# A change to a kernel

A Trainium2 kernel in raw Bass. Each change is traced through the code before it is run; then its result is given, and at the end why.

## The inputs

The reference program's inputs, by name, type and shape:

~~~text
x: float32 [4, 512, 256]
ctx_1024: float32 [4, 1601, 256]
L0_xattn_gamma_media: float32 [256]
L0_xattn_beta_media: float32 [256]
L0_xattn_gamma_lat: float32 [256]
L0_xattn_beta_lat: float32 [256]
L0_xattn_Wq: float32 [256, 1024]
L0_xattn_bq: float32 [1024]
L0_xattn_Wkv: float32 [256, 2048]
L0_xattn_bkv: float32 [2048]
L0_xattn_Wo: float32 [1024, 256]
L0_xattn_bo: float32 [256]
L0_ffn_w_router: float32 [256, 8]
L0_ffn_w1: float32 [8, 256, 1024]
L0_ffn_w2: float32 [8, 1024, 256]
L0_ffn_bias: float32 [1, 1, 256]
L1_xattn_Wq: float32 [256, 256]
L1_xattn_Wk: float32 [256, 256]
L1_xattn_Wv: float32 [256, 256]
L1_ffn_W1: float32 [8, 256, 1024]
L1_ffn_b1: float32 [8, 1024]
L1_ffn_W2: float32 [8, 1024, 256]
L1_ffn_b2: float32 [8, 256]
L1_ffn_Wr: float32 [256, 8]
L1_ffn_br: float32 [8]
~~~

## The kernel

This version passes the check below. Parts that the changes do not touch are left out, as marked.

~~~python
import itertools
from contextlib import ExitStack
import concourse.bass as bass
from concourse import mybir
F32 = mybir.dt.float32
F16 = mybir.dt.float16
BF16 = mybir.dt.bfloat16
ALU = mybir.AluOpType
ACT = mybir.ActivationFunctionType
AX = mybir.AxisListType
P = 128
B, S, D = 4, 512, 256
M = 1601
KC = D // P
NT = B * S // P
ST = S // P
MT = -(-M // P)
MR = M - (MT - 1) * P
WS = 16.0
# ... lines 20 to 22 left out
JT0 = -(-J0 // P)
JR0 = J0 - (JT0 - 1) * P
INNER = H0 * DH0
# ... lines 26 to 30 left out
    def __init__(self, eng, sem, base=0, ):
        self.eng, self.sem, self.count, self.base = eng, sem, 0, base
# ... lines 33 to 47 left out
def attention0(nc, X, identf, io):
    KCH = chunks(J0)
    NK = len(KCH)
    NH = B * H0
    SCALE = DH0 ** -0.5 / (WS * WS)
    UNITS = [(j, j + 1) for j in range(0, JT0 - 1, 2)] + [(JT0 - 1,)]
# ... lines 54 to 59 stand in the diff
    def rows0(j):
        return rows(j, JT0, JR0)
    def uid(n, u):
        return n * U + u
    def tiles_of(q):
        return UNITS[q % U]
    def head_items(n):
        at = [[[] for _ in range(4)] for _ in range(U)]
        b, h = divmod(n, H0)
        if n + 1 < NH:
            m = n + 1
            for u, p, what in ((0, 0, ("Q", m)), (0, 1, ("K", m, 0)), (1, 0, ("K", m, 1)), (1, 1, ("M", m, 0, 0)),
                               (1, 2, ("M", m, 1, 0)), (2, 0, ("K", m, 2)), (2, 2, ("M", m, 2, 0)),
                               (2, 3, ("M", m, 3, 0)), (3, 0, ("M", m, 0, 1)), (3, 1, ("K", m, 3)),
                               (3, 2, ("M", m, 1, 1)), (4, 0, ("M", m, 2, 1)), (4, 1, ("K", m, 4)),
                               (4, 2, ("M", m, 3, 1)), (4, 3, ("M", m, 0, 2)), (5, 0, ("M", m, 1, 2)),
                               (5, 1, ("M", m, 2, 2)), (5, 2, ("M", m, 3, 2)), (5, 3, ("M", m, 0, 3)),
                               (6, 0, ("M", m, 1, 3)), (6, 1, ("M", m, 2, 3)), (6, 2, ("M", m, 3, 3)),
                               (6, 3, ("L", m))):
                at[u][p].append(what)
        g = n // 2 + 1
        if 2 * g < NH:
# ... lines 82 to 85 left out
            for i, (u, p) in enumerate(places):
                at[u][p].append(("V", g, first + i))
        if b + 1 < B and h in (H0 - 4, H0 - 3):
            order = [2, 3, 4, 5, 6] if h == H0 - 4 else [7, 8, 9, 0, 1]
            for (u, p), t in zip(((1, 2), (3, 3), (5, 0), (7, 2), (8, 0)), order):
                at[u][p].append(("T", b + 1, t))
        if n >= 1:
            at[3][2].append(("S", n - 1))
            at[4][1].append(("O", n - 1, 0))
# ... lines 95 to 116 stand in the diff
    FR = list(itertools.accumulate(N_DVE[w[0]] for w in ALL))
    TORD = {w: i for i, w in enumerate(w for w in ALL if w[0] == "T")}
    def after_act(what):
        return AH[IDX[what]]
    def after_dve(what):
        return FR[IDX[what]]
    def turned(b, group):
        return max(TORD[("T", b, 2 * group)], TORD[("T", b, 2 * group + 1)]) + 1
    PER_POOL = len(ON_POOL)
    PER_DVE = JT0 - PER_POOL
# ... lines 127 to 129 left out
    def low_pool(q):
        n, u = divmod(q, U)
        return n * PER_POOL + sum(1 for w in range(u + 1) for i in range(len(UNITS[w])) if (w, i) in ON_POOL)
    def added(q):
# ... lines 134 to 146 stand in the diff
    RSTD = {(0, "x"): 1, (0, "l"): 2, (0, "c"): 3}
    for b in range(1, B):
        RSTD[b, "x"], RSTD[b, "c"], RSTD[b, "l"] = 3 * b + 1, 3 * b + 2, 3 * b + 3
    NORM_AT = {(0, 0): [("xs", 0, 4)], (0, 1): [("xa", 0, 4)],
               (1, 0): [("cs", 0, 3)], (1, 1): [("cs", 3, 6)], (1, 2): [("cs", 6, 8)], (1, 3): [("cs", 8, 9)],
               (1, 7): [("cs", 9, 11)], (1, 8): [("cs", 11, 13)],
               (2, 0): [("ca", 0, 6)], (2, 1): [("ca", 6, 13)], (2, 7): [("ln", 0, 4)], (2, 8): [("ls", 0, 4)],
               (3, 0): [("la", 0, 4)], (3, 1): [("cn", 0, 3)], (3, 2): [("cn", 3, 6)], (3, 3): [("cn", 6, 8)],
               (3, 7): [("cn", 8, 11)], (3, 8): [("cn", 11, 13)], (4, 0): [("sn", 0, 4)]}
# ... lines 156 to 159 left out
    for n in range(NH):
        for u in range(U):
            if n // H0 + 1 < B and (n % H0, u) in BIAS_AT:
# ... lines 163 to 167 left out
    with ExitStack() as ctx:
        def sb(name, shape, dt):
            return ctx.enter_context(nc.sbuf_tensor("a_" + name, shape, dt))
        def pb(name, shape, dt=F32):
            return ctx.enter_context(nc.psum_tensor("a_" + name, shape, dt))
        used = []
        def sem(name):
            used.append(ctx.enter_context(nc.semaphore("a_" + name)))
            return used[-1]
        wqh, wql = sb("wqh", [P, KC, INNER], F16), sb("wql", [P, KC, INNER], F16)
        wkvh, wkvl = sb("wkvh", [P, KC, 2 * INNER], F16), sb("wkvl", [P, KC, 2 * INNER], F16)
        woh, wol = sb("woh", [P, H0, D], F16), sb("wol", [P, H0, D], F16)
# ... lines 180 to 212 left out
        stage_l = vl[:, :, :, :].rearrange("p a j n -> p (a j n)").bitcast(F32)
        wkv_f = stage_v[:, 0:4096].rearrange("p (k n) -> p k n", k=KC)
        wq_f = stage_l[:, 0:2048].rearrange("p (k n) -> p k n", k=KC)
        wo_f = pf[:, 0:2, :, :].rearrange("p a b s -> p (a b s)").rearrange("p (h n) -> p h n", h=H0)
# ... lines 217 to 222 stand in the diff
        s_wh = sem("wh")
# ... lines 224 to 229 stand in the diff
        s_it = sem("it")
        s_ah = sem("ah")
        s_fr = sem("fr")
        s_xl = sem("xl")
# ... lines 234 to 246 left out
        s_x = sem("x")
        def clear():
            with nc.Block(no_gpsimd_drain=True) as last:
                @last.gpsimd
                def _(g):
                    for one in used:
                        g.sem_clear(one)
        ctx.callback(clear)
        block = ctx.enter_context(nc.Block(no_gpsimd_drain=True))
        @block.sync
        def _(sp):
            def load_context(b):
                src = io["ctx_1024"][b, :, :]
# ... lines 260 to 272 stand in the diff
        @block.gpsimd
        def _(g):
            for t, v in ((mhalf, -0.5), (onef, 1.0), (four, 4.0), (mv, 0.0), (oneb, 1.0), (zcol, 0.0)):
                g.memset(t[:], v).then_inc(s_const, 1)
# ... lines 277 to 281 left out
            def rstds(b, which):
                lo, hi = (ST, ST + MT) if which == "c" else (0, ST)
                g.wait_ge(s_st, NORMED[b, {"x": "xa", "c": "ca", "l": "la"}[which]])
                g.tensor_scalar(ve[:, lo:hi], mv[:, lo:hi, 1], EPS, None, ALU.add).then_inc(s_pool, 1)
                pools[0] += 1
                g.wait_ge(s_pool, pools[0])
                g.tensor_tensor(rstd[:, lo:hi], ve[:, lo:hi], mhalf[:, lo:hi], ALU.pow).then_inc(s_rstd, 1)
            def add_to_x(t, src):
                if t in x_last:
                    g.wait_ge(s_x, x_last[t])
                g.tensor_tensor(X[:, t, :], X[:, t, :], src, ALU.add).then_inc(s_x, 1)
# ... lines 293 to 296 left out
            def item(what):
                if what[0] == "T":
# ... lines 299 to 302 left out
                    g.wait_ge(s_ah, after_act(what))
                    g.tensor_tensor(xtl[:, b % 2, k, c0:c0 + cn], tmp[:, o % 2, 0:cn], xth[:, b % 2, k, c0:c0 + cn],
                                    ALU.subtract).then_inc(s_xl, 1)
                elif what[0] == "O":
                    _, n, half = what
                    g.wait_ge(s_ah, after_act(what))
# ... lines 309 to 330 left out
                                minus[:, :].unsqueeze(1).broadcast_to([P, ST, P]),
                                mc[:, n % 2, :].unsqueeze(2).broadcast_to([P, ST, P]), ALU.mult).then_inc(s_mrow, 1)
            def low(q, i):
                r = rows0(tiles_of(q)[i])
                g.wait_ge(s_pH, q + 1)
                g.tensor_tensor(pl[0:r, q % RP, i, :], pf[0:r, q % RF, i, :], ph[0:r, q % RP, i, :],
                                ALU.subtract).then_inc(s_pG, 1)
            for which in ("x", "l", "c"):
                rstds(0, which)
            for what in OPEN:
                item(what)
            row(0)
            g.wait_ge(s_fr, after_dve(("B", 1)))
            for it in range(ST):
                output_bias(0, it)
            for n in range(NH):
                b, h = divmod(n, H0)
                for u in range(U):
                    q = uid(n, u)
                    if b + 1 < B and (h, u) in RSTD_AT:
                        rstds(b + 1, RSTD_AT[h, u])
                    if b + 1 < B and (h, u) in BIAS_AT:
# ... lines 353 to 364 left out
                            item(what)
            sum_lo(NH - 1)
            for what in CLOSE:
                item(what)
# ... lines 369 to 394 stand in the diff
                    act.wait_ge(s_it, i + 1)
                    act.activation(qh[:, n % 2, :], ps[:, :], ACT.Identity, bias=bq[:, h:h + 1]).then_inc(s_ah, 1)
                elif what[0] == "K":
                    _, n, c = what
# ... lines 399 to 401 left out
                    act.activation(kh[:, n % 2, c0:c0 + cn], ps[:, 0:cn], ACT.Identity,
                                   bias=bkv[:, h:h + 1]).then_inc(s_ah, 1)
                elif what[0] == "V":
# ... lines 405 to 407 left out
                    act.activation(vh[0:r, g % 2, j, :], ps[0:r, 0:2 * DH0], ACT.Copy).then_inc(s_ah, 1)
                elif what[0] == "T":
# ... lines 410 to 415 left out
                    act.activation(xth[:, b % 2, k, c0:c0 + cn], ps[:, 0:cn], ACT.Identity, bias=be[:, k:k + 1],
                                   scale=gg[:, k:k + 1]).then_inc(s_ah, 1)
                    if o >= 2:
                        act.wait_ge(s_xl, o - 1)
                    act.activation(tmp[:, o % 2, 0:cn], ps[:, 0:cn], ACT.Identity, bias=be[:, k:k + 1],
                                   scale=gg[:, k:k + 1]).then_inc(s_ah, 1)
                elif what[0] == "O":
                    _, n, half = what
                    act.wait_ge(s_it, i + 1)
                    act.wait_ge(s_fr, after_dve(("S", n)))
                    if n >= 1:
                        act.wait_ge(s_x, Y_ADDED[n - 1, half])
                    for w in range(2):
                        it = 2 * half + w
                        act.activation(yt[:, half, w, :], ps[:, w * D:(w + 1) * D], ACT.Identity, bias=zcol[:, 0:1],
                                       scale=rl[:, n % 2, it:it + 1]).then_inc(s_ah, 1)
            def sum_hi(n):
# ... lines 433 to 435 left out
                act.activation(sh[:, :], acc[:, n % 2, :], ACT.Copy).then_inc(s_sh, 1)
            def out_hi(n):
                act.wait_ge(s_pv, uid(n, U - 1) + 1)
                if n >= 1:
# ... lines 440 to 445 stand in the diff
            for n in range(NH):
                for u in range(U):
                    q = uid(n, u)
                    k, r = len(UNITS[u]), rows0(UNITS[u][-1])
# ... lines 450 to 462 left out
                    act.activation(pf[0:r, q % RF, 0:k, :], psS[q % 2][0:r, 0:k, :], ACT.Exp,
                                   scale=SCALE).then_inc(s_pF, 1)
# ... lines 465 to 468 left out
                    act.activation(ph[0:r, q % RP, 0:k, :], psS[q % 2][0:r, 0:k, :], ACT.Exp,
                                   scale=SCALE).then_inc(s_pH, 1)
# ... lines 471 to 476 left out
        @block.tensor
        def _(pe):
            def triple(out, hi, lo, xh_, xl_, first=True, last=True):
                pe.matmul(out, hi, xh_, start=first, stop=False)
# ... lines 481 to 495 stand in the diff
                    b, h = divmod(n, H0)
                    if h == 0:
                        pe.wait_ge(s_xl, turned(b, 0))
                    if n == 0:
# ... lines 500 to 504 left out
                elif what[0] == "K":
# ... lines 506 to 516 left out
                elif what[0] == "V":
# ... lines 518 to 525 left out
                    for k in range(KC):
                        cs = slice(j * P, j * P + r)
# ... lines 528 to 530 left out
                elif what[0] == "M":
                    _, n, it, c = what
                    c0, cn = KCH[c]
                    pe.wait_ge(s_ah, max(after_act(("Q", n)), after_act(("K", n, c))))
                    ins = pe.matmul(ps[:, 0:cn], qh[:, n % 2, it * P:(it + 1) * P], kh[:, n % 2, c0:c0 + cn],
                                    start=True, stop=True)
                elif what[0] == "L":
                    n = what[1]
                    c0, cn = KCH[-1]
                    pe.wait_ge(s_ah, max(after_act(("Q", n)), after_act(("K", n, NK - 1))))
# ... lines 541 to 550 left out
                elif what == ("B", 0):
                    pe.wait_ge(s_wo, 16)
# ... lines 553 to 555 left out
                elif what == ("B", 1):
                    pe.wait_ge(s_fr, after_dve(("B", 0)))
                    ins = pe.matmul(ps[:, 0:D], onef[0:1, :], brow[:, :], start=True, stop=True)
                elif what[0] == "T":
                    _, b, t = what
                    group, k = divmod(t, KC)
                    if group == 0:
                        pe.wait_ge(s_st, NORMED[b, "sn"])
                    else:
                        pe.wait_ge(s_st, NORMED[b, "cn", min(4 * group - 1, MT - 1)])
# ... lines 566 to 572 left out
                else:
# ... lines 574 to 576 left out
                    for w in range(2):
                        cs = slice((2 * half + w) * P, (2 * half + w + 1) * P)
                        ins = triple(ps[:, w * D:(w + 1) * D], oh[:, cs], ol[:, cs], woh[:, h, :], wol[:, h, :])
                ins.then_inc(s_it, 1)
            def score(n, u, i):
                q, p, j = uid(n, u), n % 2, UNITS[u][i]
                r = rows0(j)
                js = slice(j * P, j * P + r)
                if i == 0:
                    if q >= 2:
# ... lines 587 to 592 stand in the diff
                    pe.wait_ge(s_mrow, n + 1)
                ins = pe.matmul(ps, oneb[:, 0:r], mrow[:, p, :], start=False, stop=True)
                if i == len(UNITS[u]) - 1:
                    ins.then_inc(s_sP, 1)
            def value(q, i):
# ... lines 598 to 606 left out
                if n % 2 == 0:
                    pe.wait_ge(s_fr, after_dve(("V", g, j)))
# ... lines 609 to 640 left out
                item(what)
        @block.vector
        def _(v):
            def x_tile(b, u):
# ... lines 645 to 651 stand in the diff
                        if b >= 1:
                            v.wait_ge(s_it, max(IDX[("T", b - 1, 0)], IDX[("T", b - 1, 1)]) + 1)
                    elif kind == "cn":
                        v.wait_ge(s_rstd, RSTD[b, "c"])
                    elif kind == "sn":
                        v.wait_ge(s_rstd, RSTD[b, "l"])
                    elif kind in ("xa", "ca", "la", "ls"):
                        v.wait_ge(s_st, NORMED[b, {"xa": "xs", "ca": "cs", "la": "ls", "ls": "ln"}[kind]])
                for u in range(lo, hi):
                    r = rows(u, MT, MR) if kind[0] == "c" else P
                    if kind == "xs":
                        ins = v.bn_stats(st[:, u, :], x_tile(b, u))
                    elif kind == "ls":
                        ins = v.bn_stats(st[:, u, :], lat[:, u, :])
                    elif kind == "cs":
                        ins = v.bn_stats(st[0:r, ST + u, :], cx[0:r, u, :])
                    elif kind in ("xa", "la"):
                        ins = v.bn_aggr(mv[:, u, :], st[:, u, :])
                    elif kind == "ca":
                        ins = v.bn_aggr(mv[0:r, ST + u, :], st[0:r, ST + u, :])
                    elif kind == "ln":
                        ins = v.tensor_scalar(lat[:, u, :], x_tile(b, u), mv[:, u, 0:1], rstd[:, u:u + 1],
                                              ALU.subtract, ALU.mult)
                    elif kind == "sn":
                        ins = v.tensor_scalar(lat[:, u, :], lat[:, u, :], mv[:, u, 0:1], rstd[:, u:u + 1],
                                              ALU.subtract, ALU.mult)
                    else:
                        ins = v.tensor_scalar(cx[0:r, u, :], cx[0:r, u, :], mv[0:r, ST + u, 0:1],
                                              rstd[0:r, ST + u:ST + u + 1], ALU.subtract, ALU.mult)
                    ins.then_inc(s_st, 1)
            def whole(b, kind):
                norm(b, kind, 0, SIZE[kind])
            def split(i, lo, f, hi):
                v.wait_ge(s_wh, i + 1)
# ... lines 686 to 692 stand in the diff
                    v.wait_ge(s_ah, AH[i])
                    v.scalar_tensor_tensor(ql[:, n % 2, :], ps[:, :], bq[:, h:h + 1], qh[:, n % 2, :], ALU.add,
                                           ALU.subtract).then_inc(s_fr, 1)
                elif what[0] == "K":
# ... lines 697 to 699 left out
                    v.wait_ge(s_ah, AH[i])
                    v.scalar_tensor_tensor(kl[:, n % 2, c0:c0 + cn], ps[:, 0:cn], bkv[:, h:h + 1],
                                           kh[:, n % 2, c0:c0 + cn], ALU.add, ALU.subtract).then_inc(s_fr, 1)
                elif what[0] == "V":
                    _, g, j = what
                    r = rows0(j)
                    v.wait_ge(s_ah, AH[i])
                    v.tensor_tensor(vl[0:r, g % 2, j, :], ps[0:r, 0:2 * DH0], vh[0:r, g % 2, j, :],
                                    ALU.subtract).then_inc(s_fr, 1)
                elif what[0] == "M":
                    _, n, it, c = what
                    v.wait_ge(s_it, i + 1)
                    v.tensor_reduce(mx[:, n % 2, it, c:c + 1], ps[:, 0:KCH[c][1]], AX.X, ALU.max).then_inc(s_fr, 1)
                elif what[0] == "S":
                    v.wait_ge(s_it, i + 1)
                    v.reciprocal(rl[:, what[1] % 2, :], ps[:, 0:ST]).then_inc(s_fr, 1)
                elif what == ("B", 0):
                    v.wait_ge(s_it, i + 1)
                    v.tensor_copy(brow[:, :], ps[0:1, 0:D]).then_inc(s_fr, 1)
                elif what == ("B", 1):
                    v.wait_ge(s_it, i + 1)
                    v.tensor_copy(bb[:, :], ps[:, 0:D]).then_inc(s_fr, 1)
                elif what[0] == "L":
# ... lines 723 to 725 left out
                    v.tensor_reduce(mx[:, n % 2, :, NK - 1], ps[:, 0:ST * cn].rearrange("p (t n) -> p t n", n=cn),
                                    AX.X, ALU.max).then_inc(s_fr, 1)
            def maximum(n):
                v.wait_ge(s_fr, after_dve(("L", n)))
# ... lines 730 to 733 left out
                v.tensor_tensor(pl[0:r, q % RP, i, :], pf[0:r, q % RF, i, :], ph[0:r, q % RP, i, :],
                                ALU.subtract).then_inc(s_pL, 1)
            def out_lo(n):
                v.wait_ge(s_oH, n + 1)
# ... lines 738 to 755 stand in the diff
            maximum(0)
            for n in range(NH):
                b, h = divmod(n, H0)
                for u in range(U):
# ... lines 760 to 779 left out
def experts(nc, X, identf, io, layer, yd, out, pool_sems):
    E, F = 8, 1024
    FT = F // P
    T = B * S
# ... lines 784 to 786 left out
    NC = E * CAP // CH if layer == 0 else 2 * T // CH + E - 1
# ... lines 788 to 803 left out
    PH = PIECES // 2
    PS = KC * F // PH
# ... lines 806 to 808 left out
    with ExitStack() as ctx:
        tag = f"f{layer}_"
        def sb(name, shape, dt=F32):
            return ctx.enter_context(nc.sbuf_tensor(tag + name, shape, dt))
        def sem(name):
            return ctx.enter_context(nc.semaphore(tag + name))
# ... lines 815 to 861 left out
        lo, hi16 = sb("lo", [P, 2, NT]), sb("hi16", [P, 2, NT], F16)
# ... lines 863 to 878 left out
        s_wh = sem("wh")
# ... lines 880 to 889 left out
        s_cs = sem("cs")
# ... lines 891 to 897 left out
        s_hi = sem("hi")
        s_lo = sem("lo")
# ... lines 900 to 939 left out
        block = ctx.enter_context(nc.Block(no_gpsimd_drain=True))
# ... lines 941 to 975 left out
        def pe_chunk(pe, L, m, p, experts_of, c, splits, last=False):
# ... lines 977 to 992 left out
        def split_high(act, e, q):
            half, cs = q // PH, slice(q % PH * PS, (q % PH + 1) * PS)
# ... lines 995 to 997 left out
            act.activation(w, stage[:, half, cs], ACT.Copy, scale=WS).then_inc(s_wh, 1)
        def split_low(v, e, q):
            half, cs = q // PH, slice(q % PH * PS, (q % PH + 1) * PS)
            v.wait_ge(s_wh, e * PIECES + q + 1)
            w = [w16[:, bass.ds(e, 1), 2 * half + part, cs].rearrange("p a f -> p (a f)") for part in (0, 1)]
            v.scalar_tensor_tensor(w[1], stage[:, half, cs], WS, w[0], ALU.mult, ALU.subtract).then_inc(s_wl, 1)
        def act_turn(act, L, m, p):
            act.wait_ge(L.xP, m * 2 + p + 3)
            act.activation(xh[:, p, :, :].rearrange("p k t -> p (k t)"), psX[:, :], ACT.Copy).then_inc(L.xH, 1)
        def act_chunk(act, L, m, p, splits, last=False):
# ... lines 1008 to 1011 left out
            for f in range(FT):
# ... lines 1013 to 1017 left out
                act.activation(hh[:, PR[f], :], ps, GELU, bias=bs, scale=1.0 / WS).then_inc(L.hH, 1)
                act.wait_ge(L.hL, done(FT, n + dn, pf))
                act.activation(hf[:, PR[f], :], ps, GELU, bias=bs, scale=1.0 / WS).then_inc(L.hF, 1)
# ... lines 1021 to 1028 left out
        def dve_bias(v, L, m, p, e, wait=True):
# ... lines 1030 to 1036 left out
        def dve_chunk(v, L, m, p, take, splits, prepare, last=False):
# ... lines 1038 to 1054 left out
        def _(sp):
            sp.dma_start(wr[:, :, :], io[names[0]].rearrange("(k p) e -> p k e", p=P)).then_inc(s_small, 16)
            if layer:
                sp.dma_start(brb[:, :], io["L1_ffn_br"].rearrange("(a e) -> a e", a=1).to_broadcast([P, E])
                             ).then_inc(s_small, 16)
                sp.dma_start(b2[:, :], io["L1_ffn_b2"]).then_inc(s_small, 16)
                sp.dma_start(b1r[:, :], io["L1_ffn_b1"].rearrange("e (f p) -> (e f) p", p=P)).then_inc(s_small, 16)
# ... lines 1062 to 1079 left out
            if layer:
                sp.dma_start(xrow[T:T + CH, 0:D].rearrange("(t p) c -> p t c", p=P), xn[:, 0:IT, :]).then_inc(s_xst, 16)
# ... lines 1082 to 1093 left out
            if layer:
# ... lines 1095 to 1100 left out
                with sp.If(found > 0):
                    sp.dma_start(X[:, :, :], yd[0:T, :].rearrange("(t p) c -> p t c", p=P)).then_inc(s_fin, 16)
                    def load_rows(m, p, c):
                        sp.wait_ge(ties.xP, m * 2 + p + 1)
                        sp.dma_start(xb[:, p, :, :], xrow[bass.ds(c * CH, CH), :].rearrange("(u p) c -> p u c", p=P)
                                     ).then_inc(ties.xb[p], 16)
# ... lines 1107 to 1202 left out
        def _(act):
# ... lines 1204 to 1206 left out
            def normalize(q):
                act.wait_ge(s_shift, q + 1)
                act.nop(nofuse=True)
                for t in range(q * NT // 2, (q + 1) * NT // 2):
                    act.activation(xn[:, t, :], X[:, t, :], ACT.Identity, bias=shift[:, t:t + 1],
                                   scale=rstd[:, t:t + 1]).then_inc(s_nt, 1)
# ... lines 1213 to 1352 left out
        def _(v):
# ... lines 1354 to 1377 left out
            def turned_low(i):
                kk, q = i % KC, i // KC
                cs = slice(q * 512, q * 512 + 512)
# ... lines 1381 to 1529 left out
            for n in TAIL:
                dve_chunk(v, main, n // 2, n % 2, take_rows(n // 2, n % 2), False, prepare_main(n // 2, n % 2),
                          last=n == NC - 1)
            if layer:
# ... lines 1534 to 1536 left out
                def take_ties(e, c, p):
                    def take(n):
                        v.wait_ge(ties.yF, n + 2)
                        for it in range(IT):
                            t = (c * 2 + p) * IT + it
                            xs = X[:, bass.ds(t, 1), :].rearrange("p a c -> p (a c)")
# ... lines 1543 to 1563 left out
def attention1(nc, X, identf, io, xd):
    H, DH = 8, 32
# ... lines 1566 to 1571 left out
    SCALE = DH ** -0.5
# ... lines 1573 to 1576 left out
    NB = 3
# ... lines 1578 to 1580 left out
    WHOLE = U - 1
# ... lines 1582 to 1620 left out
    OPEN = [("W", 0), ("W", 1), ("W", 2)] + keys_and_values(0)
    OPEN[9:9] = queries(0)
    FIRST = [("M", 0, it, c) for it, c in MAXIMA] + [("L", 0), ("X", 0)]
    AT = [head_items(n) for n in range(NH)]
    CLOSE = [("F", NH - 1)]
    ALL = OPEN + FIRST + [w for at in AT for unit in at for place in unit for w in place] + CLOSE
    IDX = {w: i for i, w in enumerate(ALL)}
    N_ACT = {"W": 1, "T": 1, "K": 1, "V": 1, "N": 1, "Q": 1, "M": 0, "L": 0, "X": 0, "F": 0}
    AH = list(itertools.accumulate(N_ACT[w[0]] - (w[0] == "V" and w[2] == WHOLE) for w in ALL))
# ... lines 1630 to 1653 left out
    with ExitStack() as ctx:
        def sb(name, shape, dt=F32):
            return ctx.enter_context(nc.sbuf_tensor("c_" + name, shape, dt))
        def pb(name, shape):
            return ctx.enter_context(nc.psum_tensor("c_" + name, shape, F32))
        def sem(name):
            return ctx.enter_context(nc.semaphore("c_" + name))
# ... lines 1661 to 1683 left out
        psA = [pb(f"psA{i}", [P, 512]) for i in range(NB)]
        psS = [pb(f"psS{i}", [P, 2, S]) for i in range(2)]
# ... lines 1686 to 1688 left out
        s_one = sem("one")
        s_xin = [sem("xin0"), sem("xin1")]
        s_cx = [sem("cx0"), sem("cx1")]
# ... lines 1692 to 1694 left out
        s_it = sem("it")
        s_ah = sem("ah")
        s_fr = sem("fr")
# ... lines 1698 to 1707 left out
        s_x = sem("x")
        block = ctx.enter_context(nc.Block(no_gpsimd_drain=True))
# ... lines 1710 to 1712 left out
        def _(sp):
            for i, name in enumerate(names):
                sp.dma_start(wf[:, i, :, :], io[name].rearrange("(g p) c -> p g c", p=P)).then_inc(s_w, 16)
            sp.wait_ge(s_const, 2)
            sp.dma_start(oned.rearrange("(r m) -> r m", m=M), ones).then_inc(s_one, 16)
            def load_context(b, c):
                s = b * NK + c
                if s >= 2:
                    sp.wait_ge(s_it, last_turn(*divmod(s - 2, NK)) + 1)
                c0, cn = KCH[c]
                src = io["ctx_1024"][b, c0:c0 + cn, :]
                if cn == 512:
                    sp.dma_start(cx[:, s % 2, :, :], src.rearrange("(t p) c -> p t c", p=P)).then_inc(s_cx[s % 2], 16)
                else:
                    sp.dma_start(cx[0:cn, s % 2, 0, :], src).then_inc(s_cx[s % 2], 16)
            def stack(b):
                if b >= 2:
                    sp.wait_ge(s_sP, uid((b - 1) * H, 0))
                sp.wait_ge(s_fr, after_dve(("Q", b, G - 1)))
                for h in range(H):
                    g, r0 = h // HG, (h % HG) * DH
                    sp.wait_ge(s_fr, last_keys(b, g) + 1)
                    for piece, (k, q) in enumerate(((khs, qhs), (kls, qhs), (khs, qls))):
                        rs = slice(piece * DH, (piece + 1) * DH)
                        sp.dma_start(kst[rs, b % 2, h, :], k[r0:r0 + DH, g, :]).then_inc(s_stack[h], 16)
                        sp.dma_start(qst[rs, b % 2, h, :], q[r0:r0 + DH, g, :]).then_inc(s_stack[h], 16)
            def load_rows(b):
                src = xd[b * S:(b + 1) * S, :].rearrange("(t p) c -> p t c", p=P)
                sp.dma_start(X[:, b * ST:(b + 1) * ST, :], src).then_inc(s_xin[min(b, 1)], 16)
            for b in range(B):
                for c in range(0 if b == 0 else 2, NK):
                    load_context(b, c)
                    if (b, c) == (0, 0):
                        load_rows(0)
                    if (b, c) == (0, 1):
                        for bb in range(1, B):
                            load_rows(bb)
                        sp.wait_ge(s_one, 16)
                        sp.dma_start(kst[3 * DH:KR, :, :, :].rearrange("a s h m -> a (s h m)"),
                                     oned.rearrange("(a n) -> a n", a=1)).then_inc(s_one, 16)
                if b + 1 < B:
                    for c in range(2):
                        load_context(b + 1, c)
                stack(b)
        @block.gpsimd
        def _(g):
            def rstds(b):
                g.wait_ge(s_st, 3 * ST * b + NORMED["xa"])
                g.tensor_scalar(ve[:, :], mv[:, :, 1], EPS, None, ALU.add).then_inc(s_pool, 1)
                g.wait_ge(s_pool, b + 1 if b == 0 else b + 2)
                g.tensor_tensor(rstd[:, :], ve[:, :], mhalf[:, :], ALU.pow).then_inc(s_rstd, 1)
            for i, (t, val) in enumerate(((mhalf[:, :], -0.5), (ones, 1.0),
                                          (vst[:, :, :, :, 2 * DH:VC], WS), (vf[:, :, :, DH:2 * DH], 0.0),
                                          (vf[:, :, :, 2 * DH:VC], WS))):
                g.memset(t, val).then_inc(s_const, 1)
                g.wait_ge(s_const, i + 1)
            rstds(0)
            g.tensor_copy(ident[:, :], identf[:, :]).then_inc(s_pool, 1)
            def low(q, i):
                r = rows1(tiles_of(q)[i])
                g.wait_ge(s_pH, high(q))
                g.tensor_tensor(pl[0:r, q % RP, i, :], pf[0:r, q % RF, i, :], ph[0:r, q % RP, i, :],
                                ALU.subtract).then_inc(s_pG, 1)
            def lows(q):
                for i in range(len(tiles_of(q))):
                    if (q % U, i) not in ON_DVE and q % U != WHOLE:
                        low(q, i)
            def add_to_x(n):
                b, h = divmod(n, H)
                g.wait_ge(s_fr, after_dve(("F", n)))
                xs = X[:, b * ST:(b + 1) * ST, h * DH:(h + 1) * DH]
                g.tensor_tensor(xs, xs, yt[:, n % 2, :, :], ALU.add).then_inc(s_x, 1)
            for n in range(NH):
                b, h = divmod(n, H)
                for u in range(U):
                    q = uid(n, u)
                    if b + 1 < B and (h, u) == RSTD_AT:
                        rstds(b + 1)
                    if q >= 1:
                        lows(q - 1)
                    for place in AT[n][u]:
                        for what in place:
                            if what[0] == "F":
                                add_to_x(what[1])
            lows(NH * U - 1)
            add_to_x(NH - 1)
            g.wait_ge(s_x, NH)
        @block.scalar
        def _(act):
            def item(what):
# ... lines 1803 to 1807 left out
                if what[0] == "W":
                    act.activation(wth[:, what[1], :, :].rearrange("p k n -> p (k n)"), ps[:, :], ACT.Copy,
                                   scale=WS).then_inc(s_ah, 1)
# ... lines 1811 to 1816 left out
                elif what[0] == "K":
# ... lines 1818 to 1823 left out
                    act.activation(khs[:, gs, c0:c0 + cn],
                                   ps[:, 0:G // parts(c) * cn].rearrange("p (g n) -> p g n", n=cn), ACT.Copy,
                                   scale=1.0 / WS).then_inc(s_ah, 1)
                elif what[0] == "V":
                    _, b, u = what
                    j, k, r = UNITS[u][0], len(UNITS[u]), rows1(UNITS[u][-1])
                    act.activation(vst[0:r, b % 2, j:j + k, :, 0:DH],
                                   ps[0:r, 0:k * D].rearrange("p (t h d) -> p t h d", h=H, d=DH),
                                   ACT.Copy).then_inc(s_ah, 1)
                elif what[0] == "N":
                    act.activation(lth[:, what[2], :], ps[:, :], ACT.Copy).then_inc(s_ah, 1)
                elif what[0] == "Q":
# ... lines 1836 to 1839 left out
                    act.activation(qhs[:, g, :], ps[:, :], ACT.Copy, scale=1.0 / WS).then_inc(s_ah, 1)
            for what in OPEN:
                item(what)
            for n in range(NH):
                for u in range(U):
# ... lines 1845 to 1854 left out
                    if u == WHOLE:
                        if n >= 1:
                            act.wait_ge(s_pv, uid(n - 1, WHOLE) + 1)
                        act.activation(pw[:, :], psS[q % 2][0:r, 0, :], ACT.Exp, scale=SCALE).then_inc(s_pF, 1)
                    else:
                        act.activation(pf[0:r, q % RF, 0:k, :], psS[q % 2][0:r, 0:k, :], ACT.Exp,
                                       scale=SCALE).then_inc(s_pF, 1)
                    for what in places[1]:
                        item(what)
                    if u != WHOLE:
                        if q >= RP:
                            act.wait_ge(s_pv, q - RP + 1)
                        act.activation(ph[0:r, q % RP, 0:k, :], psS[q % 2][0:r, 0:k, :], ACT.Exp,
                                       scale=SCALE).then_inc(s_pH, 1)
# ... lines 1869 to 1871 left out
        def _(pe):
# ... lines 1873 to 1876 left out
            def item(what):
                i = IDX[what]
                ps = psA[i % NB]
                if i >= NB:
                    pe.wait_ge(s_fr, i - NB + 1)
# ... lines 1882 to 1886 left out
                elif what[0] == "T":
                    _, b, c, k = what
                    s = b * NK + c
                    pe.wait_ge(s_cx[s % 2], 16 * (s // 2 + 1))
# ... lines 1891 to 1897 left out
                elif what[0] == "K":
# ... lines 1899 to 1901 left out
                    pe.wait_ge(s_fr, max(last_turn(b, c) + 1, after_dve(("W", 2))))
# ... lines 1903 to 1923 left out
                elif what[0] == "Q":
                    _, b, g = what
                    pe.wait_ge(s_fr, max(after_dve(("N", b, KC - 1)), after_dve(("W", 2))))
# ... lines 1927 to 1956 left out
            def score(n, u, i):
# ... lines 1958 to 1960 left out
                if i == 0:
# ... lines 1962 to 1965 left out
                    if u == 0:
                        pe.wait_ge(s_fr, after_dve(("X", n)))
# ... lines 1968 to 1973 left out
            def value(q, i):
# ... lines 1975 to 1978 left out
                if u == WHOLE:
                    pe.wait_ge(s_pF, q + 1)
                    if h == 0:
                        pe.wait_ge(s_fr, after_dve(("V", b, u)))
# ... lines 1983 to 1989 left out
                if h == 0 and i == 0:
                    pe.wait_ge(s_fr, after_dve(("V", b, u)))
# ... lines 1992 to 2028 left out
        def _(v):
            def norm(b, kind, lo=0, hi=ST):
                if kind == "xa":
                    v.wait_ge(s_st, 3 * ST * b + NORMED["xs"])
                elif kind == "nx" and lo == 0:
                    v.wait_ge(s_rstd, b + 1)
                    if b >= 1:
                        v.wait_ge(s_it, max(IDX[("N", b - 1, k)] for k in range(KC)) + 1)
                if kind == "xs" and b < 2:
                    v.wait_ge(s_xin[b], 16 if b == 0 else 16 * (B - 1))
                for u in range(lo, hi):
                    if kind == "xs":
                        ins = v.bn_stats(st[:, u, :], X[:, b * ST + u, :])
                    elif kind == "xa":
                        ins = v.bn_aggr(mv[:, u, :], st[:, u, :])
                    else:
                        ins = v.tensor_scalar(xn[:, u, :], X[:, b * ST + u, :], mv[:, u, 0:1], rstd[:, u:u + 1],
                                              ALU.subtract, ALU.mult)
                    ins.then_inc(s_st, 1)
            def maximum(n):
                v.wait_ge(s_fr, after_dve(("L", n)))
                v.tensor_reduce(mc[:, n % 2, :], mx[:, n % 2, :, :], AX.X, ALU.max).then_inc(s_mc, 1)
            def item(what):
# ... lines 2052 to 2055 left out
                else:
                    v.wait_ge(s_ah, AH[i])
# ... lines 2058 to 2099 left out
                else:
# ... lines 2101 to 2106 left out
                    if n >= 2:
                        v.wait_ge(s_x, n - 1)
                    ins = v.tensor_tensor(yt[:, n % 2, :, :], both,
                                          rl[:, n % 2, :].unsqueeze(2).broadcast_to([P, ST, DH]), ALU.mult)
                ins.then_inc(s_fr, 1)
# ... lines 2112 to 2129 left out
            for n in range(NH):
                b, h = divmod(n, H)
                for u in range(U):
# ... lines 2133 to 2142 left out
                    if b + 1 < B and (h, u) in NORM_AT:
                        norm(b + 1, *NORM_AT[h, u])
# ... lines 2145 to 2148 left out
            for what in CLOSE:
                item(what)
def build(nc, io, out, phases):
    with ExitStack() as ctx:
# ... lines 2153 to 2168 stand in the diff
                g.wait_ge(s_id, 1)
                g.affine_select(out=identf[:, :], in_=identf[:, :], compare_op=ALU.not_equal, fill=1.0, base=0,
                                pattern=[[-1, P]], channel_multiplier=1).then_inc(s_id, 1)
                g.wait_ge(s_id, 2)
        if "A" in phases:
            attention0(nc, X, identf, io)
        if "B" in phases:
            experts(nc, X, identf, io, 0, sums[0], out, pool_sems[0])
        if "C" in phases:
            attention1(nc, X, identf, io, sums[0])
        if "D" in phases:
            experts(nc, X, identf, io, 1, sums[1], out, pool_sems[1])
PHASES = "ABCD"
_INS = ['x', 'ctx_1024', 'L0_xattn_gamma_media', 'L0_xattn_beta_media', 'L0_xattn_gamma_lat', 'L0_xattn_beta_lat',
        'L0_xattn_Wq', 'L0_xattn_bq', 'L0_xattn_Wkv', 'L0_xattn_bkv', 'L0_xattn_Wo', 'L0_xattn_bo',
        'L0_ffn_w_router', 'L0_ffn_w1', 'L0_ffn_w2', 'L0_ffn_bias', 'L1_xattn_Wq', 'L1_xattn_Wk', 'L1_xattn_Wv',
        'L1_ffn_W1', 'L1_ffn_b1', 'L1_ffn_W2', 'L1_ffn_b2', 'L1_ffn_Wr', 'L1_ffn_br']
def kernel(**inputs):
# ... lines 2187 to 2190 left out
    arrays, io = {}, {}
    for name in _INS:
        a = np.ascontiguousarray(inputs[name])
        arrays[f"in_{name}"] = a
        io[name] = nc.dram_tensor(f"in_{name}", a.shape, F32, kind="ExternalInput").ap()
# ... lines 2196 to 2199 left out
~~~

## The check

Each version is built for the chip and then run in the instruction-level simulator with its race detector on. The run must end, and the outputs must be finite and agree with the reference within bounds. A version can fail by a data race, a semaphore race, a deadlock, NaN or inf, wrong values, a read of memory that it has not written, or a refusal by the build. The simulator fills memory that was never written with NaN and refuses most reads of bytes that still belong to an earlier tile.

## Change 1, to the kernel above

~~~diff
--- before.py
+++ after.py
@@ -54,6 +54,7 @@
     U = len(UNITS)
     LAG, RF, RP = 2, 3, 4
     NB = 3
+    NOPEN = NB + 4
     TOP = U - 2
     SUM_AT = 2
     ON_POOL = {(4, 1), (5, 1), (6, 1)}
@@ -95,22 +96,25 @@
             at[5][1].append(("O", n - 1, 1))
         return at
     def opening():
-        out = [("T", 0, 0), ("T", 0, 1), ("T", 0, 2), ("T", 0, 3), ("Q", 0), ("K", 0, 0)]
-        v = 0
+        out = [("T", 0, 0), ("T", 0, 1), ("Q", 0), ("K", 0, 0), ("T", 0, 2), ("T", 0, 3)]
+        out += [("V", 0, j) for j in range(ST)]
         for c in range(1, NK):
             if c + 1 < NK:
                 out += [("T", 0, 2 * c + 2), ("T", 0, 2 * c + 3)]
             out.append(("K", 0, c))
             for it in range(ST):
-                out += [("M", 0, it, c - 1), ("V", 0, v)]
-                v += 1
-        out.insert(out.index(("M", 0, 0, 0)), ("B", 0))
-        return out + [("L", 0), ("B", 1), ("V", 0, v)]
+                out.append(("M", 0, it, c - 1))
+                if ST * c + it < JT0:
+                    out.append(("V", 0, ST * c + it))
+        out.insert(out.index(("M", 0, 0, 1)), ("B", 0))
+        return out + [("L", 0), ("B", 1)]
     OPEN = opening()
     AT = [head_items(n) for n in range(NH)]
     CLOSE = [("S", NH - 1), ("O", NH - 1, 0), ("O", NH - 1, 1)]
     ALL = OPEN + [w for at in AT for unit in at for place in unit for w in place] + CLOSE
     IDX = {w: i for i, w in enumerate(ALL)}
+    BANK = [i % NOPEN if i < len(OPEN) else i % NB for i in range(len(ALL))]
+    LAST = [max((j for j in range(max(0, i - 2 * NOPEN), i) if BANK[j] == BANK[i]), default=None) for i in range(len(ALL))]
     N_ACT = {"Q": 1, "K": 1, "V": 1, "T": 2, "O": 2, "M": 0, "L": 0, "S": 0, "B": 0}
     N_DVE = {"Q": 1, "K": 1, "V": 1, "T": 0, "O": 0, "M": 1, "L": 1, "S": 1, "B": 1}
     AH = list(itertools.accumulate(N_ACT[w[0]] for w in ALL))
@@ -134,13 +138,15 @@
         n, u = divmod(q, U)
         return n * (JT0 - 1) + (2 * u + 1 if u < U - 1 else JT0 - 1)
     SIZE = {"xs": ST, "xa": ST, "cs": MT, "ca": MT, "ln": ST, "ls": ST, "la": ST, "cn": MT, "sn": ST}
-    ORDER = [["xs", "xa", "ln", "ls", "la", "sn", "cs", "ca", "cn"]]
-    ORDER += [["xs", "xa", "cs", "ca", "ln", "ls", "la", "cn", "sn"]] * (B - 1)
+    CS1, CS2, CN1 = 4, 9, 4
+    ORDER = [[("xs", 0), ("xa", 0), ("ln", 0), ("ls", 0), ("la", 0), ("cs", 0, CS1), ("sn", 0), ("cs", CS1, CS2),
+              ("cs", CS2, MT), ("ca", 0), ("cn", 0, CN1), ("cn", CN1, MT)]]
+    ORDER += [[(k, 0) for k in ("xs", "xa", "cs", "ca", "ln", "ls", "la", "cn", "sn")]] * (B - 1)
     NORMED = {}
     steps = 0
     for b, order in enumerate(ORDER):
-        for kind in order:
-            for i in range(SIZE[kind]):
+        for kind, lo, *hi in order:
+            for i in range(lo, hi[0] if hi else SIZE[kind]):
                 steps += 1
                 NORMED[b, kind, i] = steps
             NORMED[b, kind] = steps
@@ -217,6 +223,7 @@
         psA = [pb(f"psA{i}", [P, 512]) for i in range(NB)]
         psS = [pb(f"psS{i}", [P, 2, S]) for i in range(2)]
         psO = pb("psO", [P, S])
+        banks = [one[:, :] for one in psA] + [one[:, i, :] for one in psS for i in range(2)]
         s_const = sem("const")
         s_small = sem("small")
         s_wk, s_wq, s_wv, s_wo = sem("wk"), sem("wq"), sem("wv"), sem("wo")
@@ -224,6 +231,7 @@
         s_wl = sem("wl")
         s_b16 = sem("b16")
         s_cx = sem("cx")
+        s_xin = [sem("xin0"), sem("xin1")]
         s_st = sem("st")
         s_pool = sem("pool")
         s_rstd = sem("rstd")
@@ -260,13 +268,24 @@
                 sp.dma_start(cx[:, 0:MT - 1, :],
                              src[0:(MT - 1) * P, :].rearrange("(t p) c -> p t c", p=P)).then_inc(s_cx, 16)
                 sp.dma_start(cx[0:MR, MT - 1, :], src[(MT - 1) * P:M, :]).then_inc(s_cx, 16)
+            def load_rows(b):
+                sp.dma_start(X[:, b * ST:(b + 1) * ST, :], io["x"][b, :, :].rearrange("(t p) c -> p t c", p=P)
+                             ).then_inc(s_xin[min(b, 1)], 16)
+            load_rows(0)
             load_context(0)
+            wkv_d = io["L0_xattn_Wkv"].rearrange("(k p) n -> p k n", p=P)
+            sp.dma_start(wq_f, io["L0_xattn_Wq"].rearrange("(k p) n -> p k n", p=P)).then_inc(s_wq, 16)
             for name, t, k in (("L0_xattn_gamma_media", gm, KC), ("L0_xattn_beta_media", bm, KC),
                                ("L0_xattn_gamma_lat", gl, KC), ("L0_xattn_beta_lat", bl, KC),
                                ("L0_xattn_bq", bq, H0), ("L0_xattn_bkv", bkv, 2 * H0)):
                 sp.dma_start(t[:, :], io[name].rearrange("(k p) -> p k", p=P),
                              allow_slow_non_contiguous=True).then_inc(s_small, 16)
             sp.dma_start(bo[:, :], io["L0_xattn_bo"].rearrange("(a n) -> a n", a=1)).then_inc(s_small, 16)
+            sp.dma_start(wkv_f[:, :, 0:INNER], wkv_d[:, :, 0:INNER]).then_inc(s_wk, 16)
+            sp.dma_start(wkv_f[:, :, INNER:], wkv_d[:, :, INNER:]).then_inc(s_wv, 16)
+            sp.dma_start(wo_f, io["L0_xattn_Wo"].rearrange("(h p) n -> p h n", p=P)).then_inc(s_wo, 16)
+            for b in range(1, B):
+                load_rows(b)
             for b in range(1, B):
                 sp.wait_ge(s_it, IDX[("T", b - 1, 9)] + 1)
                 load_context(b)
@@ -369,26 +388,16 @@
             g.wait_ge(s_x, xadds[0])
         @block.scalar
         def _(act):
-            act.wait_ge(s_cx, 32)
-            wkv_d = io["L0_xattn_Wkv"].rearrange("(k p) n -> p k n", p=P)
-            act.dma_start(wq_f, io["L0_xattn_Wq"].rearrange("(k p) n -> p k n", p=P)).then_inc(s_wq, 16)
-            act.dma_start(wkv_f[:, :, 0:INNER], wkv_d[:, :, 0:INNER]).then_inc(s_wk, 16)
-            act.dma_start(wkv_f[:, :, INNER:], wkv_d[:, :, INNER:]).then_inc(s_wv, 16)
-            act.dma_start(wo_f, io["L0_xattn_Wo"].rearrange("(h p) n -> p h n", p=P)).then_inc(s_wo, 16)
             act.wait_ge(s_wq, 16)
             act.activation(wqh[:, :, :], wq_f, ACT.Copy, scale=WS).then_inc(s_wh, 1)
             act.wait_ge(s_wk, 16)
             act.activation(wkvh[:, :, 0:INNER], wkv_f[:, :, 0:INNER], ACT.Copy, scale=WS).then_inc(s_wh, 1)
-            act.wait_ge(s_wv, 16)
-            act.activation(wkvh[:, :, INNER:], wkv_f[:, :, INNER:], ACT.Copy, scale=WS).then_inc(s_wh, 1)
-            act.wait_ge(s_wo, 16)
-            act.activation(woh[:, :, :], wo_f, ACT.Copy, scale=WS).then_inc(s_wh, 1)
             act.wait_ge(s_small, 16 * 7)
             act.wait_ge(s_const, 7)
             act.wait_ge(s_b16, 2)
             def item(what):
                 i = IDX[what]
-                ps = psA[i % NB]
+                ps = banks[BANK[i]]
                 if what[0] == "Q":
                     n = what[1]
                     h = n % H0
@@ -440,6 +449,12 @@
                     act.wait_ge(s_it, IDX[("O", n - 1, 1)] + 1)
                 act.activation(oh[:, :], psO[:, :], ACT.Copy, scale=1.0 / 64).then_inc(s_oH, 1)
             for what in OPEN:
+                if what == OPEN[2]:
+                    act.wait_ge(s_wv, 16)
+                    act.activation(wkvh[:, :, INNER:], wkv_f[:, :, INNER:], ACT.Copy, scale=WS).then_inc(s_wh, 1)
+                if what == ("V", 0, 0):
+                    act.wait_ge(s_wo, 16)
+                    act.activation(woh[:, :, :], wo_f, ACT.Copy, scale=WS).then_inc(s_wh, 1)
                 item(what)
             act.wait_ge(s_wl, 4)
             act.wait_ge(s_it, IDX[("B", 0)] + 1)
@@ -481,15 +496,16 @@
                 pe.matmul(out, hi, xl_, start=False, stop=False)
                 return pe.matmul(out, lo, xh_, start=False, stop=last)
             def free(i):
-                if i < NB:
+                last = LAST[i]
+                if last is None:
                     return
-                if ALL[i - NB][0] in "TO":
-                    pe.wait_ge(s_ah, AH[i - NB])
+                if ALL[last][0] in "TO":
+                    pe.wait_ge(s_ah, AH[last])
                 else:
-                    pe.wait_ge(s_fr, FR[i - NB])
+                    pe.wait_ge(s_fr, FR[last])
             def item(what):
                 i = IDX[what]
-                ps = psA[i % NB]
+                ps = banks[BANK[i]]
                 free(i)
                 if what[0] == "Q":
                     n = what[1]
@@ -587,6 +603,9 @@
                         pe.wait_ge(s_pH, q - 1)
                     if u == 0:
                         pe.wait_ge(s_fr, max(after_dve(("Q", n)), after_dve(("K", n, NK - 1))))
+                    if q < 2:
+                        pe.wait_ge(s_fr, FR[len(OPEN) - 1])
+                        pe.wait_ge(s_ah, AH[len(OPEN) - 1])
                 ps = psS[q % 2][0:r, i, :]
                 triple(ps, kh[:, p, js], kl[:, p, js], qh[:, p, :], ql[:, p, :], True, False)
                 if u == 0 and i == 0:
@@ -645,7 +664,9 @@
                 return X[:, b * ST + u, :]
             def norm(b, kind, lo, hi):
                 if lo == 0:
-                    if kind == "cs":
+                    if kind == "xs" and b < 2:
+                        v.wait_ge(s_xin[b], 16 if b == 0 else 16 * (B - 1))
+                    elif kind == "cs":
                         v.wait_ge(s_cx, 32 * (b + 1))
                     elif kind == "ln":
                         v.wait_ge(s_rstd, RSTD[b, "x"])
@@ -686,7 +707,7 @@
                 v.scalar_tensor_tensor(lo, f, WS, hi, ALU.mult, ALU.subtract).then_inc(s_wl, 1)
             def item(what):
                 i = IDX[what]
-                ps = psA[i % NB]
+                ps = banks[BANK[i]]
                 if what[0] == "Q":
                     n = what[1]
                     h = n % H0
@@ -738,18 +759,26 @@
                 v.scalar_tensor_tensor(ol[:, :], psO[:, :], 1.0 / 64, oh[:, :], ALU.mult,
                                        ALU.subtract).then_inc(s_oL, 1)
             v.wait_ge(s_const, 7)
-            for kind in ("xs", "xa", "ln", "ls", "la", "sn", "cs"):
+            for kind in ("xs", "xa", "ln", "ls", "la"):
                 whole(0, kind)
-            whole(0, "ca")
+            norm(0, "cs", 0, CS1)
+            whole(0, "sn")
             v.wait_ge(s_small, 16 * 7)
             v.tensor_scalar(bq[:, :], bq[:, :], WS, None, ALU.mult).then_inc(s_b16, 1)
             v.tensor_scalar(bkv[:, 0:H0], bkv[:, 0:H0], WS, None, ALU.mult).then_inc(s_b16, 1)
-            whole(0, "cn")
             split(0, wql[:, :, :], wq_f, wqh[:, :, :])
             split(1, wkvl[:, :, 0:INNER], wkv_f[:, :, 0:INNER], wkvh[:, :, 0:INNER])
-            split(2, wkvl[:, :, INNER:], wkv_f[:, :, INNER:], wkvh[:, :, INNER:])
+            norm(0, "cs", CS1, CS2)
             v.wait_ge(s_b16, 2)
             for what in OPEN:
+                if what == ("K", 0, 0):
+                    norm(0, "cs", CS2, MT)
+                    whole(0, "ca")
+                if what == ("T", 0, 2):
+                    split(2, wkvl[:, :, INNER:], wkv_f[:, :, INNER:], wkvh[:, :, INNER:])
+                    norm(0, "cn", 0, CN1)
+                if what == ("V", 0, 2):
+                    norm(0, "cn", CN1, MT)
                 if what == ("B", 0):
                     split(3, wol[:, :, :], wo_f, woh[:, :, :])
                 item(what)
@@ -2153,16 +2182,11 @@
         X = ctx.enter_context(nc.sbuf_tensor("X", [P, NT, D], F32))
         identf = ctx.enter_context(nc.sbuf_tensor("identf", [P, P], F32))
         s_id = ctx.enter_context(nc.semaphore("s_id"))
-        s_x = ctx.enter_context(nc.semaphore("s_x"))
         pool_sems = [([ctx.enter_context(nc.semaphore(f"f{l}_xb{p}")) for p in range(2)],
                       [ctx.enter_context(nc.semaphore(f"f{l}_ys{p}")) for p in range(2)],
                       ctx.enter_context(nc.semaphore(f"f{l}_bst"))) for l in range(2)]
         sums = [nc.dram_tensor(f"f{l}_sums", (B * S + 2 * P, D), F32, kind="Internal").ap() for l in range(2)]
         with nc.Block(no_gpsimd_drain=True) as block:
-            @block.sync
-            def _(sp):
-                sp.dma_start(X[:, :, :], io["x"].rearrange("b (t p) c -> p (b t) c", p=P)).then_inc(s_x, 16)
-                sp.wait_ge(s_x, 16)
             @block.gpsimd
             def _(g):
                 g.memset(identf[:, :], 0.0).then_inc(s_id, 1)
~~~

### Trace

1. The diff, hunk by hunk.
 - `NOPEN = NB + 4` = 7 is new.
 - `opening()` is reordered, and `BANK`/`LAST` are added.
 - `ORDER` for b = 0 is cut into pieces (`CS1, CS2, CN1 = 4, 9, 4`), which moves the `s_st` counts.
 - `banks` joins psA and psS; `s_xin` is new.
 - The SP queue now loads X and the four weights (`s_xin`, `s_wq`, `s_wk`, `s_wv`, `s_wo`).
 - ACT loses its DMAs and its `s_cx` wait; two weight copies move into its OPEN loop.
 - `ps = banks[BANK[i]]` on ACT, PE and DVE; `free` uses `LAST`; `score` gains waits for q < 2.
 - `norm` waits on `s_xin` for `"xs"`.
 - The DVE prologue is split: parts of cs, ca and cn and splits 2 and 3 sit inside its OPEN loop.
 - `build` loses its X load and `s_x`.

2. Sizes. The item lists use K chunks 0 to 4, T 0 to 9 and units 0 to 8, so NK = 5, U = 9, JT0 = 17, ST = 4 and MT = 13.

3. Does the new `opening()` still name every item once? V 0..3 come first. Then c = 1 gives 4..7, c = 2 gives 8..11, c = 3 gives 12..15, and c = 4 gives 16 only, by `ST * c + it < JT0`. T 0..9 all appear, and each group precedes its V tiles. `("M", 0, 0, 1)` exists in c = 2, so the insert works. The list is complete.

4. Do `banks` and `LAST` cover reuse? There are three psA banks and two psS tensors of two 512-column halves: 7 entries, each one 2 KiB bank. Inside OPEN, `LAST[i]` = i-7, and the first seven are None. For the first items after OPEN, BANK is i % 3, and the 14-item window holds every residue mod 7, so the most recent user is found. Later, `LAST[i]` = i-3. `free` waits for the final reader: ACT for T and O, DVE otherwise. Reuse is covered.

5. Could a score overwrite an OPEN item in psS? Unit q = 0 takes psS[0] and q = 1 takes psS[1]. Both wait `FR[len(OPEN) - 1]` and `AH[len(OPEN) - 1]`, the totals for OPEN. Closed.

6. X loading. `s_xin[0]` gets 16 from batch 0, and `s_xin[1]` gets 48 from three DMAs. DVE waits 16 at b = 0 and 16 * 3 = 48 at b = 1, the full count in both cases. Per the Trainium skill's DMA page only the full count means that all data landed, and 48 can be met only by all three. Batches 2 and 3 follow on the same DVE queue. Closed.

7. Do the `s_st` counts match DVE issue order? ORDER gives xs 4, xa 8, ln 12, ls 16, la 20, cs 0..3 24, sn 28, cs 4..8 33, cs 9..12 37, ca 50, cn 0..3 54, cn 4..12 63. DVE issues xs, xa, ln, ls, la, cs(0,4), sn, cs(4,9) before OPEN, reaching 33. It issues cs(9,13) and ca before `("K", 0, 0)`, cn(0,4) before `("T", 0, 2)` and cn(4,13) before `("V", 0, 2)`. The order agrees.

8. Weight copies. ACT raises `s_wh` to 1 and 2 before OPEN, to 3 before Q0 (`OPEN[2]`) and to 4 before V0. DVE split(0) and split(1) need 1 and 2. ACT waits `s_b16` 2 only after those copies, and DVE issues both `s_b16` increments before its splits. No cycle there.

9. Does anything that Q0 needs now lie behind Q0 on DVE? ca used to run before the whole OPEN loop; now it runs at K0, after Q0. The consumer of ca is on Pool: `for which in ("x", "l", "c"): rstds(0, which)`, followed by `for what in OPEN: item(what)`. No hunk touches these lines. `rstds(0, "c")` begins with `g.wait_ge(s_st, NORMED[0, "ca"])`, which is `s_st` >= 50.

10. Pool at that point. x and l pass: la reaches 20, `s_rstd` becomes 2, and sn may run. Then Pool stops at `s_st` >= 50. Its T items, which hold the printed `.then_inc(s_xl, 1)`, come later on the same queue. The Trainium skill's PSUM page describes the GpSimd queue as strict FIFO, so they cannot pass that wait. `s_xl` remains 0.

11. PE. T0 waits `NORMED[0, "sn"]` = 28, which DVE meets; T0 and T1 run, and ACT turns them. `tmp` blocks nothing yet: ACT waits on `s_xl` only from o >= 2. Next on PE is Q0: `if h == 0: pe.wait_ge(s_xl, turned(b, 0))`. In the new order TORD of T0 is 0 and of T1 is 1, so turned(0, 0) = 2. PE needs `s_xl` >= 2 and it is 0.

12. ACT. It copies the V weights (`s_wh` 3), then Q0 does `act.wait_ge(s_it, i + 1)` with i = 2, hence `s_it` >= 3. T0 and T1 leave `s_it` at 2. ACT stops with `s_ah` = 4.

13. DVE. The loop takes T0 and T1 (N_DVE of T is 0), then `("Q", 0)`. None of the `if what ==` tests before it names Q, so `item` runs `v.wait_ge(s_ah, AH[i])` with AH[2] = 2 + 2 + 1 = 5. `s_ah` is 4, so DVE stops. `norm(0, "cs", CS2, MT)` and `whole(0, "ca")` stand one trip later, and `s_st` stays at 33.

14. The cycle: Pool needs `s_st` 50 from DVE; DVE needs `s_ah` 5 from ACT; ACT needs `s_it` 3 from PE; PE needs `s_xl` 2 from Pool's T items, which stand behind Pool's wait. Could another engine raise `s_xl`? Its increment is on Pool's subtraction for T, and every other printed use is a wait. Could DVE supply ca earlier? The only call for b = 0 is the one under `("K", 0, 0)`, and the prologue call `whole(0, "ca")` is removed. In the version before, ca preceded OPEN on DVE, so Pool was released without Q0.

15. Remaining place: the V items write vh, where the staged weights appear to lie, so split(2) must read first. DVE issues split(2) at T2, before V0, but PE's wait before V is left out. The cycle stops the run before any V item anyway.

16. Weighing. Banks, counts and loads close. The cycle among Pool, DVE, ACT and PE depends on no timing and is met on every schedule, in the first items of the opening. The forecast is that the run stops with four engines waiting on each other.

Verdict before the run: it deadlocks (chance of passing: 3 in 100).

### Result

The version deadlocked.

~~~text
DeadlockException: Deadlock detected!
simulate(): machine quiescent with 41 timeline(s) still parked — deadlock:
  core 0 I-121: parked on SemWait { wait: SyncWait { sync_type: semaphore, id: 123, ant_name: Some("a_st"), wait_mode: sem_ge_imm, wait_value: Some(50), wait_reg: None }, receive_overhead_ns: 35 }
  core 0 I-17373: parked on SemWait { wait: SyncWait { sync_type: semaphore, id: 127, ant_name: Some("a_ah"), wait_mode: sem_ge_imm, wait_value: Some(5), wait_reg: None }, receive_overhead_ns: 7 }
[cut]
~~~

## Trying a fix

Step 14 found it: "a_st" at 50 is Pool's `rstds(0, "c")`, and "a_ah" at 5 matches DVE's Q0 wait. The repair must let Pool subtract T0 and T1 before that wait; moving it, not `ca`, keeps the new DVE order.

~~~diff
--- before.py
+++ after.py
@@ -355,7 +355,9 @@
                 g.tensor_tensor(pl[0:r, q % RP, i, :], pf[0:r, q % RF, i, :], ph[0:r, q % RP, i, :],
                                 ALU.subtract).then_inc(s_pG, 1)
-            for which in ("x", "l", "c"):
+            for which in ("x", "l"):
                 rstds(0, which)
             for what in OPEN:
+                if what == ("T", 0, 2):
+                    rstds(0, "c")
                 item(what)
             row(0)
~~~

Pool raises `s_xl` to 2 before it waits for `s_st` 50, so Q0 completes and DVE reaches `ca`. The new wait precedes T2, whose `cn` needs `s_rstd` 3, and K0 likely needs only group 0. The x, l, c order keeps every `RSTD` count. The left-out waits in V, guarding the staged weights, remain the main risk; a race there could have been hidden by the deadlock. Chance of passing: 83 in 100.

The patched version passed the check.

The run confirms that releasing T0 and T1 ahead of Pool's wait for ca lets the run finish with the checked outputs; the patched version was not run on a chip. The patch cures the fault without a new wait and gives up no part of the change. The forecast's words on K0 and on the waits in V rest on left-out lines, which the pass supports but does not print.

## Why change 1 failed

An engine's queue runs in order, so a wait placed ahead of a loop holds back every item of that loop. It is safe only if its producer needs, directly or through other engines, none of those items. Before the change `whole(0, "ca")` stood ahead of DVE's OPEN loop and needed no OPEN item, so Pool's wait always ended. The change put Q0 ahead of ca on DVE, and Q0 needs Pool's T items.

A chip would hang too (not run): the waits are real semaphore waits in the program, and the Trainium skill's debugging page names unsatisfiable waits as a cause of hangs.

The trace in hindsight. The forecast was right. Steps 9 to 14 decided it and hold: the ring depends on queue order and counts, not on timing. Pool's place for `rstds(0, "c")` was the point to watch, since no hunk touched it.

Step 15 rests on left-out lines, the placement of vh and PE's wait before V, and says so. The patched version keeps split(2) before V0 on DVE, and its pass settles the doubt for the simulator only. The bank and score checks in steps 4 and 5 also fit that pass.

To carry over. When a producer moves from before a loop to inside it, find every engine that waits for its count ahead of its own copy of that loop, and check whether the loop items now issued before the producer need, directly or through other engines, anything that engine issues after that wait.
